# A change to a kernel

A Trainium2 kernel in raw Bass. Each change is traced through the code before it is run; then its result is given, and at the end why.

## The inputs

From the reference program:

~~~python
kernel_name = 'mk_vit_tower_postln_d1_tok_img768_r4_c46509'
~~~

The reference program's inputs, by name, type and shape:

~~~text
x: float32 [64, 3, 96, 96]
L0_tok_ln_gamma: float32 [3840]
L0_tok_ln_beta: float32 [3840]
L0_tok_W: float32 [192, 3840]
L0_tok_b: float32 [192]
L0_attn_Wq: float32 [192, 192]
L0_attn_bq: float32 [192]
L0_attn_Wk: float32 [192, 192]
L0_attn_bk: float32 [192]
L0_attn_Wv: float32 [192, 192]
L0_attn_bv: float32 [192]
L0_attn_rel_table: float32 [255, 192]
L0_attn_Wpk: float32 [192, 192]
L0_attn_bpk: float32 [192]
L0_attn_Wpq: float32 [192, 192]
L0_attn_bpq: float32 [192]
L0_attn_Wo: float32 [192, 192]
L0_attn_bo: float32 [192]
L0_ffn_g1: float32 [192]
L0_ffn_b1: float32 [192]
L0_ffn_g2: float32 [192]
L0_ffn_b2: float32 [192]
L0_ffn_Wr: float32 [192]
L0_ffn_br: float32 []
L0_ffn_Wq: float32 [192, 192]
L0_ffn_bq: float32 [192]
L0_ffn_Wk: float32 [192, 192]
L0_ffn_bk: float32 [192]
L0_ffn_Wv: float32 [192, 192]
L0_ffn_bv: float32 [192]
L0_ffn_Wo: float32 [192, 192]
L0_ffn_bo: float32 [192]
L0_ffn_Wm: float32 [192, 192]
L0_ffn_bm: float32 [192]
L0_ffn_W1: float32 [192, 768]
L0_ffn_bf1: float32 [768]
L0_ffn_W2: float32 [768, 192]
L0_ffn_bf2: float32 [192]
~~~

## The kernel

This version passes the check below. Parts that the changes do not touch are left out, as marked.

~~~python
from contextlib import ExitStack
import concourse.bass as bass
from concourse import mybir
F32 = mybir.dt.float32
ALU = mybir.AluOpType
ACT = mybir.ActivationFunctionType
AX = mybir.AxisListType
P = 128
B = 64
GRID = 6
T = GRID * GRID
D = 192
HALF = D // 2
H = 12
DH = D // H
FF = 4 * D
CH = 3
PATCH = 16
PDIM = PATCH * PATCH * 5 * CH
EPS = 1e-5
NT = B * T // P
TPR = NT // GRID
TOK = B * T
CHUNK = TPR * P
REL = 2 * T - 1
WIN = T + 1
NB = 12
NQ = NB // 2 + 1
ROW = CH * NQ * B
QW = NQ * B
GQ = 3
NR = 4
H3 = 3
GW = H3 * DH
OROWS = 64 + GW
HT_COLS = H * T
PAIRS = B // 2
NSEL = 5
SLOT = NSEL + 1
BIAS_ROWS = ["tok_b", "bv1", "bo1", "b1", "bm", "bo2", "bf2"]
COLS = ["bq1", "bk1", "bpk", "bpq", "bq2", "bk2", "g1", "b1", "g2", "b2", "bv2"]
WCH = 24
NMIX = 9
WRAW = WCH + 6
def build(nc, x, wtok, gam, bet, watt, wout, relt, wffn, w2, brow, col, bf1, br, cst, lower, out):
    with ExitStack() as ctx:
        def sb(name, shape):
            return ctx.enter_context(nc.sbuf_tensor(name, shape, F32))
        def sem(name):
            return ctx.enter_context(nc.semaphore(name))
# ... lines 51 to 59 left out
        bias = sb("bias", [P, len(BIAS_ROWS), D])
        cs = sb("cs", [P, 2 * P + 6 + 2 + 2 + 1 + T])
        colb = sb("colb", [HALF, 2 * len(COLS)])
        bf1s = sb("bf1s", [P, FF // P])
        brs = sb("brs", [P, 1])
        st = sb("st", [P, 128])
        ident = cs[:, 0:P]
        ident2 = cs[:, P:2 * P]
        hmask = cs[0:HALF, 2 * P:2 * P + 6]
        emask = cs[0:HALF, 2 * P + 6:2 * P + 8]
        sidem = cs[:, 2 * P + 8:2 * P + 10]
        imgc = cs[:, 2 * P + 10:2 * P + 11]
        rowc = cs[:, 2 * P + 11:2 * P + 11 + T]
        def brow_bc(name):
            return bias[:, BIAS_ROWS.index(name), :]
        def fcol(name, m):
            k = 2 * COLS.index(name) + m
            return colb[:, k:k + 1]
# ... lines 78 to 120 left out
        FFC = 5 * D + 1 + FF
# ... lines 122 to 170 left out
        idx = ctx.enter_context(nc.sbuf_tensor("idx", [P, 4], mybir.dt.uint32))
# ... lines 172 to 175 left out
        bank = ctx.enter_context(nc.psum_tensor("bank", [P, 8, 512], F32))
        vd = nc.dram_tensor("v_scratch", [TOK, D], F32, kind="Internal").ap()
        v2d = nc.dram_tensor("v2_scratch", [TOK, D], F32, kind="Internal").ap()
        nd = nc.dram_tensor("normed_scratch", [TOK, D], F32, kind="Internal").ap()
        sd = nc.dram_tensor("chosen_scratch", [TOK, D], F32, kind="Internal").ap()
        cd = nc.dram_tensor("c_scratch", [B, T, HT_COLS], F32, kind="Internal").ap()
# ... lines 182 to 238 left out
        s_inv = sem("probs_inv")
        s_nrm = sem("probs_ready")
        pt_ps = sem("probsT_ps")
        pt_sb = sem("probsT_ready")
# ... lines 243 to 315 left out
        XCH = [(0, 1), (1, 3), (3, 5), (5, 7), (7, 9), (9, 11), (11, 12)]
        xv = xs
        def window(i):
            return [(a, 2 * i - 1 + a) for a in range(4) if 0 <= 2 * i - 1 + a < NB]
        def load_x(eng, k):
            r0, r1 = XCH[k]
            for h in range(2):
                eng.dma_start(xs[64 * h:64 * h + 64, r0:r1, :, 1 - h:NQ - h, :],
                              x[64 * h:64 * h + 64, r0:r1, :, :, :]).then_inc(s_x[k], 16)
# ... lines 325 to 328 left out
            def load_w(k):
                sp.dma_start(wraw[:, 6 * k:6 * k + 6, :], wtok[:, 6 * k:6 * k + 6, :]).then_inc(s_w[k], 16)
# ... lines 331 to 339 left out
            sp.dma_start(wos[:, :, :], wout).then_inc(s_wat, 16)
            sp.wait_ge(rsq_ready, NB)
            sp.dma_start(relts, relt).then_inc(s_rel, 16)
            for ip in range(T // 2):
                sp.wait_ge(c_ready, 2 * ip + 2)
                sp.dma_start(cd[:, 2 * ip:2 * ip + 2, :],
                             ax[0:B, 2 * ip * HT_COLS:(2 * ip + 2) * HT_COLS].rearrange("p (i c) -> p i c", i=2)
                             ).then_inc(c_out, 16)
            sp.wait_ge(c_out, 16 * (T // 2))
            sp.wait_ge(ring_zero, 1)
            for k in range(2):
                sp.dma_start(sd.rearrange("(k n p) o -> k p n o", k=2, p=P)[k],
                             ann[:, 0:9 * D].rearrange("p (n o) -> p n o", o=D)).then_inc(zero_out, 16)
            sp.wait_ge(zero_out, 32)
            def load_c(g):
                if g >= 2:
                    sp.wait_ge(s_sum, 2 * g - 2)
                for ib in range(2):
                    sp.dma_start(cring[64 * ib:64 * ib + T, g % 2, :, :],
                                 cd[4 * g + ib:4 * g + ib + 3:2, :, :].rearrange("n i c -> i n c")
                                 ).then_inc(c_in[g % 2], 16)
            def load_v(g):
                if g >= 2:
                    sp.wait_ge(o_ps, 2 * g - 2)
                if g == 0:
                    sp.wait_ge(pad_zero, 1)
                for r in range(H3):
                    sp.dma_start(vbd[T * r:T * r + T, g % 2, :, :].rearrange("p n (k c) -> p (n k) c", c=GW)[:, :, r * DH:(r + 1) * DH],
                                 vd.rearrange("(t b) (k c) -> t (b k) c", b=B, c=GW)[:, 16 * g:16 * g + 16, r * DH:(r + 1) * DH]
                                 ).then_inc(v_in[g % 2], 16)
            load_c(0)
            for g in range(PAIRS // 2):
                if g + 1 < PAIRS // 2:
                    load_c(g + 1)
                if g == 0:
                    for k in range(3):
                        sp.wait_ge(vz_out[k], 32)
                load_v(g)
            sp.wait_ge(s_ps, PAIRS)
            sp.dma_start(wf, wffn).then_inc(s_wf, 16)
            sp.dma_start(w2s, w2).then_inc(s_wf, 16)
            sp.dma_start(lows, lower.partition_broadcast(P)).then_inc(s_low, 16)
            for i in range(GRID):
                sp.wait_ge(n_ready, TPR * (i + 1))
                sp.dma_start(nd[i * CHUNK:(i + 1) * CHUNK, :].rearrange("(n p) o -> p n o", p=P),
                             norm[:, TPR * i:TPR * i + TPR, :]).then_inc(nd_out, 16)
                sp.wait_ge(v2_ready, TPR * (i + 1))
                sp.dma_start(v2d[i * CHUNK:(i + 1) * CHUNK, :].rearrange("(n p) o -> p n o", p=P),
                             v2s[:, TPR * i:TPR * i + TPR, 0:D]).then_inc(v2_out, 16)
            sp.wait_ge(v2_out, 16 * GRID)
            sp.wait_ge(vj_zero, 1)
            for ib in range(2):
                sp.dma_start(vj[64 * ib:64 * ib + T, :, :],
                             v2d.rearrange("(t n e) o -> e t n o", t=T, e=2)[ib]).then_inc(vj_in, 16)
            def load_chosen(i):
                if i >= 4:
                    sp.wait_ge(h2_ready, TPR * (i - 3))
                sp.dma_start(scr[:, TPR * (i % 4):TPR * (i % 4) + TPR, :],
                             sd[i * CHUNK:(i + 1) * CHUNK, :].rearrange("(n p) o -> p n o", p=P)).then_inc(sc_in[i % 4], 16)
            sp.wait_ge(sc_out, 48)
            for i in range(4):
                load_chosen(i)
            for n in range(NT):
                if n in (0, TPR):
                    load_chosen(4 + n // TPR)
                sp.wait_ge(y_out, n + 1)
                sp.dma_start(out[:, 2 * n:2 * n + 2, :].rearrange("b t o -> t b o"), nat[:, n, :]).then_inc(s_out, 16)
            sp.wait_ge(s_out, 16 * NT)
        @block.tensor
        def _(pe):
            def tok_product(n, a, r, first, last):
                k = 0
                for s in range(2):
                    for c in range(CH):
                        q0 = 2 * (n % TPR) + s
                        pe.matmul(bank[:, n % (2 * TPR), 0:D + 1], xs[:, r, c, q0:q0 + 2, :], wg[:, a, s, c, :],
                                  start=(first and k == 0), stop=(last and k == 2 * CH - 1))
                        k += 1
            def tok_squares(i):
                pe.wait_ge(ss_ready, i + 1)
                for n in range(TPR * i, TPR * i + TPR):
                    pe.matmul(bank[:, n % (2 * TPR), D + 8:D + 9], ssum[:, i % 2, n % TPR * P:n % TPR * P + P], ones[:, 0:1],
                              start=True, stop=True).then_inc(tok_ps, 1)
            def tok_row(i):
                rows = window(i)
                for k in range(7):
                    if XCH[k][0] <= rows[-1][1] < XCH[k][1]:
                        pe.wait_ge(s_x[k], 32)
                if i == 0:
                    for a, r in rows:
                        pe.wait_ge(s_x[(r + 1) // 2], 32)
                        pe.wait_ge(wg_ready, {1: 4, 2: 6, 3: 7}[a])
                        for n in range(TPR):
                            tok_product(n, a, r, a == 1, a == 3)
                else:
                    pe.wait_ge(wg_ready, 8)
                    for n in range(TPR * i, TPR * i + TPR):
                        if n >= 2 * TPR:
                            pe.wait_ge(h_ready, n - 2 * TPR + 1)
                        for a, r in rows:
                            tok_product(n, a, r, (a, r) == rows[0], (a, r) == rows[-1])
                        if n == TPR + 1:
                            pe.wait_ge(red_ready, 2)
                            for k in range(2):
                                mm = pe.matmul(bank[:, 6, k * D:(k + 1) * D], ones[:, :], red[:, k, :], start=True, stop=True)
                            mm.then_inc(swcb_ps, 1)
                tok_squares(i)
            def h_turn(n):
                pe.wait_ge(h_ready, n + 1)
                if n >= 2:
                    pe.wait_ge(ht_ready, n - 1)
                for m in range(2):
                    mm = pe.transpose(bank[0:HALF, 6 + n % 2, m * P:(m + 1) * P],
                                      nat[:, n, m * HALF:(m + 1) * HALF], ident)
                mm.then_inc(htr_ps, 1)
            pe.wait_ge(ones_set, 1)
            pe.wait_ge(pads_left, 1)
            pe.wait_ge(pads_right, 1)
            for i in range(GRID):
                tok_row(i)
                if i == 1:
                    pe.wait_ge(s_cst, 16)
                    pe.wait_ge(swb_ready, 2)
                if i:
                    for n in range(TPR * (i - 1), TPR * i):
                        h_turn(n)
            for jj in range(TPR):
                h_turn(TPR * (GRID - 1) + jj)
            pe.wait_ge(s_wat, 32)
            pe.wait_ge(s_rel, 16)
            pe.wait_ge(h_ready, NT)
            for v in range(2):
                for m in range(2):
                    for kk in range(2):
                        mm = pe.matmul(bank[0:HALF, 0, (2 * v + m) * REL:(2 * v + m + 1) * REL],
                                       wat[:, 3 + v, kk, m * HALF:(m + 1) * HALF], relts[:, v, kk, :],
                                       start=(kk == 0), stop=(kk == 1))
            mm.then_inc(pk_ps, 1)
            pe.wait_ge(pk_sb, 1)
            for i in range(GRID):
                pe.wait_ge(ht_ready, TPR * (i + 1))
                for which in range(2):
                    for m in range(2):
                        u = 4 * i + 2 * which + m
                        if u >= 6:
                            o = u - 6
                            if o % 4 < 2:
                                pe.wait_ge(q_ready, 2 * (o // 4) + o % 4 + 1)
                            else:
                                pe.wait_ge(k_ready, 2 * (2 * (o // 4) + o % 4 - 2) + 2)
                        for kk in range(2):
                            mm = pe.matmul(bank[0:HALF, u % 6, 0:CHUNK], wat[:, which, kk, m * HALF:(m + 1) * HALF],
                                           ht[:, kk, i * CHUNK:(i + 1) * CHUNK], start=(kk == 0), stop=(kk == 1))
                        mm.then_inc(qk_ps, 1)
            pe.wait_ge(q_ready, 2 * GRID)
            pe.wait_ge(k_ready, 4 * GRID)
            pe.wait_ge(bd_ready, 4)
            for jp in range(T // 2):
                if jp >= 4:
                    pe.wait_ge(p2c_act, jp - 3)
                    pe.wait_ge(p2c_dve, jp - 3)
                dst = bank[:, jp % 4, 0:H * WIN].rearrange("p (g m e w) -> p g m e w", g=GQ, m=2, e=2)
                for m in range(2):
                    for e in range(2):
                        mm = pe.matmul(dst[:, :, m, e, :],
                                       ke[:, m, e, 2 * jp:2 * jp + 2, :].rearrange("p t b -> p (t b)"),
                                       bdt[:, 1, m, e:6:2, T - 2 - 2 * jp:T - 2 - 2 * jp + WIN],
                                       start=True, stop=True)
                mm.then_inc(p2c_ps, 1)
            for ip in range(T // 2):
                u = ip + T // 2
                if ip < 4:
                    pe.wait_ge(p2c_act, u - 3)
                    pe.wait_ge(p2c_dve, u - 3)
                else:
                    pe.wait_ge(c_ready, 2 * (ip - 3))
                dst = bank[:, u % 4, 0:H * WIN].rearrange("p (g m e w) -> p g m e w", g=GQ, m=2, e=2)
                for m in range(2):
                    mm = pe.matmul(dst[:, :, m, :, :],
                                   qt[:, m, 2 * ip:2 * ip + 2, :].rearrange("p t b -> p (t b)"),
                                   bdt[:, 0, m, :, T - 2 - 2 * ip:T - 2 - 2 * ip + WIN].rearrange("p (g e) w -> p g e w", e=2),
                                   start=True, stop=True)
                mm.then_inc(c2p_ps, 1)
            for n in range(NT):
                if n >= 2:
                    pe.wait_ge(vz_ready, n - 1)
                for kk in range(2):
                    mm = pe.matmul(bank[:, 6 + n % 2, 0:D], ht[:, kk, n * P:(n + 1) * P], wat[:, 2, kk, :],
                                   start=(kk == 0), stop=(kk == 1))
                mm.then_inc(v_ps, 1)
            def scores(n):
                if n >= 2:
                    pe.wait_ge(s_sum, n - 1)
                for m in range(2):
                    for ib in range(2):
                        for g in range(GQ):
                            mm = pe.matmul(bank[64 * ib:64 * ib + T, GQ * (n % 2) + g, m * 2 * T:(m + 1) * 2 * T],
                                           qt[32 * g:32 * g + 32, m, :, 2 * n + ib],
                                           ke[32 * g:32 * g + 32, m, :, :, 2 * n + ib], start=True, stop=True)
                mm.then_inc(s_ps, 1)
            def turn(n):
                pe.wait_ge(s_nrm, n + 1)
                if n:
                    pe.wait_ge(pt_sb, n)
                for k in range(4):
                    mm = pe.transpose(bank[0:H3 * T, 6, k * P:(k + 1) * P],
                                      sring[:, n % NR, k * H3 * T:(k + 1) * H3 * T], ident)
                mm.then_inc(pt_ps, 1)
            def blend(n):
                pe.wait_ge(pt_sb, n + 1)
                pe.wait_ge(v_in[n // 2 % 2], 48 * (n // 4 + 1))
                if n:
                    pe.wait_ge(o_sb, n)
                for ib in range(2):
                    for k in range(4):
                        r0, m = 64 * (k % 2), k // 2
                        mm = pe.matmul(bank[r0:r0 + GW, 7, (2 * m + ib) * T:(2 * m + ib + 1) * T],
                                       vbd[:, n // 2 % 2, 2 * (n % 2) + ib, k * GW:(k + 1) * GW],
                                       ptr[:, n % 2, k, 64 * ib:64 * ib + T], start=True, stop=True)
                mm.then_inc(o_ps, 1)
            def keep_clock(products):
                for _ in range(products):
                    pe.matmul(bank[:, 6, 0:2 * P], ident, cs[:, 0:2 * P], start=True, stop=True)
            pe.wait_ge(vz_ready, NT)
            keep_clock(8)
            pe.wait_ge(sbank_zero, 2)
            pe.wait_ge(c_ready, T)
            for n in range(PAIRS + 4):
                if n < PAIRS:
                    scores(n)
                if n < 3:
                    keep_clock((2, 5, 5)[n])
                if n == 3:
                    pe.wait_ge(pad_zero, 2)
                if 0 <= n - 3 < PAIRS:
                    turn(n - 3)
                if n >= 4:
                    blend(n - 4)
            def wo(i):
                for n in range(TPR * i, TPR * i + TPR):
                    if n >= 2:
                        pe.wait_ge(r_ready, n - 1)
                    for m in range(2):
                        mm = pe.matmul(bank[:, n % 2, 0:D], ot[:, m, 2 * n:2 * n + 2, :].rearrange("p t b -> p (t b)"),
                                       wos[:, m, :], start=(m == 0), stop=(m == 1))
                    mm.then_inc(wo_ps, 1)
            def n_turn(i):
                if i >= 2:
                    pe.wait_ge(nt_ready, 2 * (i - 1))
                for n in range(TPR * i, TPR * i + TPR):
                    pe.wait_ge(n_ready, n + 1)
                    for m in range(2):
                        mm = pe.transpose(bank[0:HALF, 4 + 2 * (i % 2) + m, n % TPR * P:n % TPR * P + P],
                                          norm[:, n, m * HALF:(m + 1) * HALF], ident)
                mm.then_inc(n_ps, 1)
            def v2_row(i):
                pe.wait_ge(nt_ready, 2 * (i + 1))
                for n in range(TPR * i, TPR * i + TPR):
                    if n >= 2:
                        pe.wait_ge(v2_ready, n - 1)
                    for kk in range(2):
                        mm = pe.matmul(bank[:, 2 + n % 2, 0:D + 1], nt_[:, kk, n * P:(n + 1) * P], wf[:, kk, WV:WV + D + 1],
                                       start=(kk == 0), stop=(kk == 1))
                    mm.then_inc(v2_ps, 1)
            pe.wait_ge(o_sb, PAIRS)
            for i in range(GRID + 3):
                if i < GRID:
                    wo(i)
                if 2 <= i < GRID + 2:
                    n_turn(i - 2)
                if i >= 3:
                    if i == 3:
                        pe.wait_ge(s_wf, 32)
                    v2_row(i - 3)
            for i in range(GRID):
                if i == 1:
                    pe.wait_ge(zz_ready, 1)
                    pe.matmul(bank[:, 6, 0:T], ident2, zz[:, :, :].rearrange("p e n -> p (e n)"),
                              start=True, stop=True).then_inc(z_ps, 1)
                for m in range(2):
                    u = 2 * i + m
                    if u >= 2:
                        pe.wait_ge(k2_ready, u - 1)
                    else:
                        pe.wait_ge(r_ready, NT)
                    for kk in range(2):
                        mm = pe.matmul(bank[0:HALF, u % 2, 0:CHUNK], wf[:, kk, WK + m * HALF:WK + (m + 1) * HALF],
                                       nt_[:, kk, i * CHUNK:(i + 1) * CHUNK], start=(kk == 0), stop=(kk == 1))
                    mm.then_inc(k2_ps, 1)
            def mix(n):
                if n == NMIX:
                    pe.wait_ge(pm_ready, 1)
                    pe.wait_ge(as_ready, 3)
                if n >= 2:
                    pe.wait_ge(x2_ready, n - 1)
                else:
                    pe.wait_ge(v2_ready, NT)
                for kk in range(2):
                    mm = pe.matmul(bank[:, 2 + n % 2, 0:D], nt_[:, kk, n * P:(n + 1) * P], wf[:, kk, WM:WM + D],
                                   start=(kk == 0), stop=(kk == 1))
                mm.then_inc(x2_ps, 1)
            for n in range(NMIX):
                mix(n)
            pe.wait_ge(oh_ready, 2)
            for m in range(2):
                pe.matmul(bank[0:HALF, 4 + m, SLOT * B:(SLOT + 1) * B], brow_bc("b1")[:, m * HALF:(m + 1) * HALF], wdiag,
                          start=True, stop=True)
            for m in range(2):
                for n in range(NT):
                    mm = pe.matmul(bank[0:HALF, 4 + m, NSEL * B:SLOT * B], norm[:, n, m * HALF:(m + 1) * HALF], pwd[:, n, :],
                                   start=(n == 0), stop=(n == NT - 1))
            pe.wait_ge(g_in, 48)
            for k in range(3):
                rows = P if k < 2 else B
                for m in range(2):
                    mm = pe.transpose(bank[0:HALF, 4 + m, k * P:k * P + rows], gsb[0:rows, k, m * HALF:(m + 1) * HALF],
                                      ident[0:rows, 0:rows])
            mm.then_inc(gt_ps, 1)
            pe.wait_ge(z_exp, 1)
            pe.wait_ge(g_ready, 2)
            for m in range(2):
                for kk in range(2):
                    mm = pe.matmul(bank[0:HALF, 6 + m, 0:NSEL * B], wf[:, kk, WQ + m * HALF:WQ + (m + 1) * HALF],
                                   gt[:, kk, 0:NSEL, :].rearrange("p s b -> p (s b)"), start=(kk == 0), stop=(kk == 1))
                mm.then_inc(q2_ps, 1)
            pe.wait_ge(x2_ready, NMIX)
            pe.wait_ge(pg_ready, 1)
            for kk in range(2):
                mm = pe.matmul(bank[:, 3, 0:D], gt[:, kk, NSEL:NSEL + 2, :].rearrange("p s b -> p (s b)"),
                               wf[:, kk, WM:WM + D], start=(kk == 0), stop=(kk == 1))
            mm.then_inc(pm_ps, 1)
            pe.wait_ge(qe_ready, 7)
            pe.wait_ge(k2_ready, 2 * GRID)
            for n in range(PAIRS):
                for ib in range(2):
                    for m in range(2):
                        q0 = 32 * (2 * ib + m)
                        mm = pe.matmul(bank[q0:q0 + 32, n // 12, n % 12 * T:n % 12 * T + T], qe[:, m, 2 * n + ib, :],
                                       kt[:, m, :, 2 * n + ib], start=True, stop=True)
                if n % 12 == 11 or n == PAIRS - 1:
                    mm.then_inc(l2_ps, 1)
            def turn2(k):
                pe.wait_ge(l2_ready, 2 * (k // 3 + 1))
                if k >= 2:
                    pe.wait_ge(t2_ready, k - 1)
                for n in range(4):
                    mm = pe.transpose(bank[0:W2X, 4 + k % 2, n * P:(n + 1) * P], s2x[:, 4 * k + n, :], ident)
                mm.then_inc(t2_ps, 1)
            def context(k):
                pe.wait_ge(t2_ready, k + 1)
                if k >= 2:
                    pe.wait_ge(c2_ready, 2 * (k - 1))
                for n in range(4):
                    for m in range(2):
                        c0 = (8 * m + 2 * n) * 32
                        mm = pe.matmul(bank[0:HALF, 6 + k % 2, c0:c0 + 64].rearrange("p (e c) -> p e c", e=2),
                                       vj[:, 4 * k + n, m * HALF:(m + 1) * HALF],
                                       pt2[:, k % 2, n, :].rearrange("p (e m c) -> p e m c", e=2, m=2)[:, :, m, :],
                                       start=True, stop=True)
                mm.then_inc(c2_ps, 1)
            pe.wait_ge(vj_in, 32)
            pe.wait_ge(q2_sb, 2)
            for k in range(PAIRS // 4 + 1):
                if k < PAIRS // 4:
                    turn2(k)
                if k:
                    context(k - 1)
            pe.wait_ge(ctx_ready, 2)
            pe.wait_ge(pm_ready, 1)
            for k in range(3):
                rows = P if k < 2 else B
                for m in range(2):
                    mm = pe.matmul(bank[0:rows, 3 + k, 0:D], o2t[:, m, :, :].rearrange("p s b -> p (s b)")[:, k * P:k * P + rows],
                                   wf[:, m, WO:WO + D], start=(m == 0), stop=(m == 1))
                mm.then_inc(as_ps, 1)
            for n in range(NMIX, NT):
                mix(n)
            def n2_turn(i):
                if i:
                    pe.wait_ge(n2t_ready, 2 * i)
                for n in range(TPR * i, TPR * i + TPR):
                    pe.wait_ge(n2_ready, n + 1)
                    for m in range(2):
                        mm = pe.transpose(bank[0:HALF, 2 + m, n % TPR * P:n % TPR * P + P],
                                          mrg[:, 2 + i % 2, n % TPR, m * HALF:(m + 1) * HALF], ident)
                mm.then_inc(n2_ps, 1)
            def ffn1(i):
                pe.wait_ge(n2t_ready, 2 * (i + 1))
                for k in range(FF // P):
                    u = 6 * i + k
                    if u >= 2:
                        pe.wait_ge(f1_ready, u - 1)
                    for kk in range(2):
                        mm = pe.matmul(bank[:, 4 + u % 2, 0:CHUNK], wf[:, kk, W1 + k * P:W1 + (k + 1) * P],
                                       nt_[:, kk, i * CHUNK:(i + 1) * CHUNK], start=(kk == 0), stop=(kk == 1))
                    mm.then_inc(f1_ps, 1)
            def ffn2(n):
                i, j = n // TPR, n % TPR
                pe.wait_ge(f1_ready, 6 * (i + 1))
                if n >= 2:
                    pe.wait_ge(y_ready, n - 1)
                for k in range(FF // P):
                    mm = pe.matmul(bank[:, 6 + n % 2, 0:D], hid[:, i % 3, k, j * P:(j + 1) * P], w2s[:, k, :],
                                   start=(k == 0), stop=(k == FF // P - 1))
                mm.then_inc(f2_ps, 1)
            for i in range(1, GRID + 2):
                if 1 <= i <= GRID:
                    n2_turn(i - 1)
                if i >= 2:
                    for n in range(TPR * (i - 2), TPR * (i - 1)):
                        ffn2(n)
                if 1 <= i <= GRID:
                    ffn1(i - 1)
        @block.vector
        def _(dve):
            dve.memset(xs[0:64, :, :, 0, :].rearrange("p r c b -> p (r c) b"), 0.0).then_inc(pads_left, 1)
            dve.memset(wgf[:, :, D:D + 1], 1.0).then_inc(wc_ready, 1)
            dve.wait_ge(wc_ready, 1)
            dve.memset(wg[0:64, 1:3, 1, :, D:D + 1], 2.0).then_inc(wg_ready, 1)
            dve.memset(wg[64:128, 1:3, 0, :, D:D + 1], 2.0).then_inc(wg_ready, 1)
            dve.wait_ge(s_gb, 32)
            def gained(k):
                dve.wait_ge(s_w[k], 16)
                scale = gams[:, 6 * k:6 * k + 6].unsqueeze(2).to_broadcast([P, 6, D])
                dst = wgf[:, 6 * k:6 * k + 6, 0:D] if k < 4 else wgc.rearrange("p a c o -> p (a c) o")
                return dve.tensor_tensor(dst, wraw[:, 6 * k:6 * k + 6, :], scale, ALU.mult)
            def centre_in(a):
                s0, s1 = wg[64:128, 1 + a, 0, :, 0:D], wg[0:64, 1 + a, 1, :, 0:D]
                dve.tensor_tensor(s0, s0, wgc[64:128, a, :, :], ALU.add).then_inc(wg_ready, 1)
                dve.tensor_tensor(s1, s1, wgc[0:64, a, :, :], ALU.add).then_inc(wg_ready, 1)
            gained(1).then_inc(wc_ready, 1)
            gained(4).then_inc(wc_ready, 1)
# ... lines 772 to 778 left out
            def channel_sum(r):
                dve.wait_ge(sq_ready, r + 1)
                dve.tensor_reduce(rsq[:, r % 6, :], sq[:, r % 2, :, :].rearrange("p c q -> p q c"), AX.X,
                                  ALU.add).then_inc(rsq_ready, 1)
            def window_squares(i):
                dve.wait_ge(eu_ready, i + 1)
                if i >= 2:
                    dve.wait_ge(tok_ps, TPR * (i - 1))
                dve.scalar_tensor_tensor(side1, esum[i % 2], sidem[:, 1:2], usum[i % 2], ALU.mult, ALU.add).then_inc(ss_part, 1)
                dve.scalar_tensor_tensor(esum[i % 2], esum[i % 2], sidem[:, 0:1], usum[i % 2], ALU.mult,
                                         ALU.add).then_inc(ss_part, 1)
                dve.wait_ge(ss_part, 2 * i + 2)
                dve.tensor_tensor(ssum[:, i % 2, :], side1[:, 0:CHUNK], esum[i % 2][:, B:B + CHUNK], ALU.add).then_inc(ss_ready, 1)
# ... lines 792 to 862 left out
            def win(u, par, flip):
                w = bank[64 * par:64 * par + 64, u % 4, 0:H * WIN].rearrange("p (h w) -> p h w", w=WIN)
                return w[:, :, 1 - par:1 - par + T]
# ... lines 866 to 888 left out
            def v3(t):
                return t.rearrange("p (h j) -> p h j", j=T)
            def total(n):
                dve.wait_ge(s_exp, n + 1)
                dve.tensor_reduce(rs[0:100, n % NR, :], v3(sring[0:100, n % NR, :]), AX.X, ALU.add).then_inc(s_tot, 1)
                dve.wait_ge(s_tot, n + 1)
                dve.reciprocal(rs[0:100, n % NR, :], rs[0:100, n % NR, :]).then_inc(s_inv, 1)
# ... lines 896 to 900 left out
                def by_group(t):
                    return t.rearrange("p g (m c) -> p g m c", m=2)
# ... lines 903 to 912 left out
            def step(ins):
                steps[0] += 1
                ins.then_inc(dve_step, 1)
            def settle():
                dve.wait_ge(dve_step, steps[0])
            def moments(k, i, src):
                for j in range(TPR):
                    step(dve.bn_stats(stats[:, j, :], src[:, TPR * i + j, :]))
                settle()
                for j in range(TPR):
                    step(dve.bn_aggr(lnb[:, k, TPR * i + j, 0:2], stats[:, j, :]))
                settle()
            def lnv(k, i, c):
                return lnb[:, k, TPR * i:TPR * i + TPR, c]
            def centre(k, dst, src, n, c=2):
                return dve.tensor_scalar(dst, src, lnb[:, k, n, 0:1], lnb[:, k, n, c:c + 1], ALU.subtract, ALU.mult)
            def resid(i):
                for n in range(TPR * i, TPR * i + TPR):
                    dve.wait_ge(wo_ps, n + 1)
                    dve.wait_ge(hb_ready, n + 1)
                    dve.tensor_tensor(nat[:, n, :], bank[:, n % 2, 0:D], nat[:, n, :], ALU.add).then_inc(r_ready, 1)
                dve.wait_ge(r_ready, TPR * (i + 1))
                moments(0, i, nat)
                dve.tensor_scalar(lnv(0, i, 2), lnv(0, i, 1), EPS, None, ALU.add).then_inc(ln_var, 1)
                dve.tensor_scalar(lnv(0, i, 3), lnv(0, i, 1), 1.0 + EPS, EPS * EPS, ALU.mult, ALU.add).then_inc(ln_var, 1)
            def n_norm(i):
                dve.wait_ge(ln_rstd, i + 1)
                for n in range(TPR * i, TPR * i + TPR):
                    centre(0, norm[:, n, :], nat[:, n, :], n, 3).then_inc(n_ready, 1)
                dve.scalar_tensor_tensor(nb1[:, TPR * i:TPR * i + TPR], lnv(0, i, 0), -1.0, lnv(0, i, 2), ALU.mult,
                                         ALU.mult).then_inc(nb_ready, 1)
# ... lines 944 to 1071 left out
            def n2_norm(i):
                dve.wait_ge(ln2_rstd, i + 1)
                if i >= 2:
                    dve.wait_ge(n2_ps, i - 1)
                for n in range(TPR * i, TPR * i + TPR):
                    centre(1, mrg[:, 2 + i % 2, n % TPR, :], norm[:, n, :], n).then_inc(n2_ready, 1)
            def final(i):
                for n in range(TPR * i, TPR * i + TPR):
                    dve.wait_ge(f2_ps, n + 1)
                    dve.wait_ge(res_ready, n + 1)
                    dve.tensor_tensor(nat[:, n, :], bank[:, 6 + n % 2, 0:D], nat[:, n, :], ALU.add).then_inc(y_ready, 1)
                dve.wait_ge(y_ready, TPR * (i + 1))
                moments(2, i, nat)
                dve.tensor_scalar(lnv(2, i, 2), lnv(2, i, 1), EPS, None, ALU.add).then_inc(ln3_var, 1)
            def out_norm(i):
                dve.wait_ge(ln3_rstd, i + 1)
                for n in range(TPR * i, TPR * i + TPR):
                    centre(2, nat[:, n, :], nat[:, n, :], n).then_inc(y_out, 1)
# ... lines 1090 to 1097 left out
        def _(act):
            for k in range(2):
                load_x(act, k)
            act.dma_start(cs[:, :], cst).then_inc(s_cst, 16)
            act.wait_ge(pads_left, 1)
            act.wait_ge(pads_right, 1)
            def squares(r):
                act.wait_ge(s_x[(r + 1) // 2], 32)
                if r >= 2:
                    act.wait_ge(rsq_ready, r - 1)
                act.activation(sq[:, r % 2, :, :].rearrange("p c q -> p (c q)"),
                               xs[:, r, :, :, :].rearrange("p c q b -> p (c q b)"), ACT.Square).then_inc(sq_ready, 1)
# ... lines 1110 to 1134 left out
            def pt_copy(n):
                act.wait_ge(pt_ps, n + 1)
                if n >= 2:
                    act.wait_ge(o_ps, n - 1)
                act.copy(ptr[0:H3 * T, n % 2, :, :], bank[0:H3 * T, 6, :].rearrange("p (k c) -> p k c", k=4)[:, :, 0:100]).then_inc(pt_sb, 1)
            def o_copy(n):
                act.wait_ge(o_ps, n + 1)
                act.copy(ot[:, :, :, 2 * n:2 * n + 2].rearrange("p m t b -> p m b t"),
                         bank[0:OROWS, 7, 0:4 * T].rearrange("p (m b t) -> p m b t", m=2, b=2)).then_inc(o_sb, 1)
# ... lines 1144 to 1154 left out
            def router_exp():
                act.wait_ge(z_ps, 1)
                act.wait_ge(nbr_ready, 1)
                act.activation(rt[:, :], bank[:, 6, 0:T], ACT.Exp, scale=-1.0, bias=nbr[:, :]).then_inc(z_exp, 1)
            def turned(i, ps_ready, sb_ready, b, gain, shift):
                act.wait_ge(ps_ready, i + 1)
                for m in range(2):
                    act.activation(nt_[:, m, i * CHUNK:(i + 1) * CHUNK], bank[0:HALF, b + m, 0:CHUNK], ACT.Identity,
                                   scale=fcol(gain, m), bias=fcol(shift, m)).then_inc(sb_ready, 1)
# ... lines 1164 to 1179 left out
            def mix_out(n):
                act.wait_ge(x2_ps, n + 1)
                act.copy(mixed[:, n, :], bank[:, 2 + n % 2, 0:D]).then_inc(x2_ready, 1)
# ... lines 1183 to 1207 left out
        def _(pool):
            def rstd_tok(i):
                pool.wait_ge(tvar, i + 1)
                pool.tensor_tensor(rst[:, :], st[:, 3 * TPR:4 * TPR], nhalf[:, 0:TPR], ALU.pow).then_inc(trstd, 1)
# ... lines 1212 to 1217 left out
            def beta_w():
                pool.wait_ge(wg_ready, 8)
                pool.wait_ge(wc_ready, 4)
                pool.wait_ge(s_gb, 32)
                pool.tensor_tensor(wraw, wraw, bets[:, :].unsqueeze(2).to_broadcast([P, WRAW, D]), ALU.mult).then_inc(wb_ready, 1)
# ... lines 1223 to 1243 left out
            for n in range(PAIRS + 1):
# ... lines 1245 to 1249 left out
                if n:
# ... lines 1251 to 1253 left out
                    pool.tensor_tensor(sv, sv, rs[0:100, k % NR, :].unsqueeze(2).to_broadcast([100, H, T]),
                                       ALU.mult).then_inc(s_nrm, 1)
            def rstd(k, i, var_ready, rstd_ready):
                pool.wait_ge(var_ready, i + 1)
                pool.tensor_tensor(lnb[:, k, TPR * i:TPR * i + TPR, 2], lnb[:, k, TPR * i:TPR * i + TPR, 2], nhalf[:, 0:TPR],
                                   ALU.pow).then_inc(rstd_ready, 1)
# ... lines 1260 to 1275 left out
            def shift_mix(n):
                pool.wait_ge(x2_ready, n + 1)
                pool.tensor_tensor(mixed[:, n, :], mixed[:, n, :], brow_bc("bm"), ALU.add).then_inc(mb_ready, 1)
# ... lines 1279 to 1287 left out
            def residual(n):
                pool.wait_ge(h2_ready, n + 1)
                pool.tensor_tensor(nat[:, n, :], nat[:, n, :], norm[:, n, :], ALU.add).then_inc(res_part, 1)
                pool.wait_ge(res_part, n + 1)
                pool.tensor_tensor(nat[:, n, :], nat[:, n, :], brow_bc("bf2"), ALU.add).then_inc(res_ready, 1)
# ... lines 1293 to 1300 left out
def kernel(**a):
# ... lines 1302 to 1320 left out
    def split(w):
        return w.reshape(2, HALF, -1).transpose(1, 0, 2)
    A, F = "L0_attn_", "L0_ffn_"
# ... lines 1324 to 1361 left out
    for name, v in arrays.items():
        feed[f"in_{name}"] = np.ascontiguousarray(v)
        args.append(nc.dram_tensor(f"in_{name}", feed[f"in_{name}"].shape, F32, kind="ExternalInput").ap())
    args.append(nc.dram_tensor("out_0", (B, T, D), F32, kind="ExternalOutput").ap())
# ... lines 1366 to 1369 left out
~~~

## The check

Each version is built for the chip and then run in the instruction-level simulator with its race detector on. The run must end, and the outputs must be finite and agree with the reference within bounds. A version can fail by a data race, a semaphore race, a deadlock, NaN or inf, wrong values, a read of memory that it has not written, or a refusal by the build. The simulator fills memory that was never written with NaN and refuses most reads of bytes that still belong to an earlier tile.

## Change 1, to the kernel above

~~~diff
--- before.py
+++ after.py
@@ -537,10 +537,14 @@
                                            qt[32 * g:32 * g + 32, m, :, 2 * n + ib],
                                            ke[32 * g:32 * g + 32, m, :, :, 2 * n + ib], start=True, stop=True)
                 mm.then_inc(s_ps, 1)
+            def keep_clock(products):
+                for _ in range(products):
+                    pe.matmul(bank[:, 6, 0:2 * P], ident, cs[:, 0:2 * P], start=True, stop=True)
             def turn(n):
-                pe.wait_ge(s_nrm, n + 1)
                 if n:
                     pe.wait_ge(pt_sb, n)
+                keep_clock(3)
+                pe.wait_ge(s_nrm, n + 1)
                 for k in range(4):
                     mm = pe.transpose(bank[0:H3 * T, 6, k * P:(k + 1) * P],
                                       sring[:, n % NR, k * H3 * T:(k + 1) * H3 * T], ident)
@@ -557,9 +561,6 @@
                                        vbd[:, n // 2 % 2, 2 * (n % 2) + ib, k * GW:(k + 1) * GW],
                                        ptr[:, n % 2, k, 64 * ib:64 * ib + T], start=True, stop=True)
                 mm.then_inc(o_ps, 1)
-            def keep_clock(products):
-                for _ in range(products):
-                    pe.matmul(bank[:, 6, 0:2 * P], ident, cs[:, 0:2 * P], start=True, stop=True)
             pe.wait_ge(vz_ready, NT)
             keep_clock(8)
             pe.wait_ge(sbank_zero, 2)
@@ -568,7 +569,7 @@
                 if n < PAIRS:
                     scores(n)
                 if n < 3:
-                    keep_clock((2, 5, 5)[n])
+                    keep_clock((4, 8, 8)[n])
                 if n == 3:
                     pe.wait_ge(pad_zero, 2)
                 if 0 <= n - 3 < PAIRS:
~~~

### Trace

1. The diff, in order.
 - `keep_clock` is defined earlier, above `turn`, with the same body. It writes bank 6, columns 0:256, all 128 partitions, and reads `ident` and `cs[:, 0:2 * P]`. It increments nothing.
 - In `turn(n)`, the `s_nrm` wait moves below the `pt_sb` wait, with `keep_clock(3)` between them.
 - The old definition is removed; it carried no waits.
 - The counts for n = 0, 1, 2 become (4, 8, 8) instead of (2, 5, 5).

2. Name and scope. All uses (`keep_clock(8)`, the call in the loop, the new call in `turn`) lie inside the same tensor-block function, and the definition now comes before the first call. `P`, `ident`, `cs`, `bank` are outer names that are not rebound there. The name resolves.

3. Operands. The stationary operand is `ident` [128, 128] and the moving one `cs[:, 0:256]`. The output is 256 fp32 columns, 1 KiB of a 2 KiB bank. The Trainium skill's page "PSUM — Partial Sum Buffer" limits a matmul output to one bank, and this fits. Who writes the inputs? `act.dma_start(cs[:, :], cst).then_inc(s_cst, 16)` fills every partition, and the tensor queue passed `pe.wait_ge(s_cst, 16)` at i == 1 of the token loop. The data is finite and landed.

4. Does the new write in `turn(n)` meet a reader of bank 6? The reader is `pt_copy(n)`: `bank[0:H3 * T, 6, :]`, then `pt_sb` +1.
 - n = 0: no `pt_sb` wait, but no `pt_copy` has anything to read yet. The earlier readers of banks 6 and 7 were the v evacuations, finished at `pe.wait_ge(vz_ready, NT)`, and the fillers of trips 0 to 2 already write bank 6 after that.
 - n = 1: `pe.wait_ge(pt_sb, 1)` comes first, so `pt_copy(0)` has completed before the filler starts.
 - n = 16: `pt_sb >= 16` means copies 0 to 15 are done.
 - n = 31: `pt_sb >= 31` means copies 0 to 30 are done.
 The reader of turn n itself waits `pt_ps >= n + 1`, raised only on the last transpose, which comes after the fillers. The bank is free for exactly that interval.

5. Was `s_nrm` also protecting bank 6? It is raised by the Pool multiply on `sring`, and the fillers do not read `sring`. The transposes that do still follow `pe.wait_ge(s_nrm, n + 1)`. Nothing that guarded `sring` is lost.

6. Could filler data survive into `ptr`? Fillers write columns 0:256; the four transposes write rows 0:108 at columns 0:128, 128:256, 256:384, 384:512, covering all that `pt_copy` reads. The skill's TensorE page says matmuls start and complete in program order, so transposes land last. Would they add instead of overwrite? The fp32 transposes of turn 1 land on what turn 0 left, with bits set by matmul writes; were they adding, turn 1 would already double up before this change. Turn 0 likewise already lands on filler output. Each filler has `start=True, stop=True`, so no group is left open across it. Rows 108:128 receive filler only, and `pt_copy` stops at row 108.

7. Do the fillers disturb bank 7 or the score banks 0 to 5? `first_mm` clears only the output's own bank, here 6. `blend` in bank 7 and `scores` in banks 0 to 5 keep their bits, and `o_copy` reads another bank, so no collision arises there.

8. Does swapping the waits make a cycle? `turn(k)` needs `pt_copy(k-1)`, which needs `pt_ps >= k` (turn k-1, an earlier trip) and `o_ps >= k - 2` (blend k-3, at trip k+1, before trip k+3). For k = 31: blend 28 at trip 32, turn 31 at trip 34. The same waits are required before the transposes as before, and the fillers wait on nothing. The ACT and Pool loops are partly left out, but their waits do not change.

9. The larger counts at n = 0, 1, 2 run before `turn(0)` at n == 3, so bank 6 has no reader then. The `pad_zero` wait still precedes `turn(0)`. After the last turn, `n_turn` and `z_ps` use bank 6 behind `pe.wait_ge(o_sb, PAIRS)`, unchanged.

10. Weighing. No fault was found. The riskiest new access is the filler's write to bank 6 ahead of `s_nrm` while the previous copy might be reading it; `pe.wait_ge(pt_sb, n)` above it closes that. The remaining doubt is a left-out line touching bank 6. The forecast is a pass.

Verdict before the run: it passes the check (chance of passing: 95 in 100).

### Result

The version passed the check.

## Why change 1 passed

A near version failed with a data race:

~~~text
PsumBankConflict: PSUM bank conflict (core 0): Activation READ(bank) and the earlier PE WRITE(bank) both use PSUM bank 6, partitions 0-31, and nothing orders them: the earlier instruction is PE instruction #750 and engine Activation is only synchronized with PE instructions through #735.
Prior Instruction I-1239 :  PE Matmult out=[dt.float32@bank_set+3072:[[4096, 128], [1, 256]]] in=[dt.float32@cs_set:[[303, 128], [1, 256]], dt.float32@cs_set:[[303, 128], [1, 128]]] start_tensor_calc=True stop_tensor_calc=True tile_size=(128, 128) tile_position=(0, 0) 
[cut]
~~~

From that version to this one:

~~~diff
--- before.py
+++ after.py
@@ -538,8 +538,12 @@
                                            ke[32 * g:32 * g + 32, m, :, :, 2 * n + ib], start=True, stop=True)
                 mm.then_inc(s_ps, 1)
+            def keep_clock(products):
+                for _ in range(products):
+                    pe.matmul(bank[:, 6, 0:2 * P], ident, cs[:, 0:2 * P], start=True, stop=True)
             def turn(n):
-                pe.wait_ge(s_nrm, n + 1)
                 if n:
                     pe.wait_ge(pt_sb, n)
+                keep_clock(3)
+                pe.wait_ge(s_nrm, n + 1)
                 for k in range(4):
                     mm = pe.transpose(bank[0:H3 * T, 6, k * P:(k + 1) * P],
@@ -558,7 +562,4 @@
                                        ptr[:, n % 2, k, 64 * ib:64 * ib + T], start=True, stop=True)
                 mm.then_inc(o_ps, 1)
-            def keep_clock(products):
-                for _ in range(products):
-                    pe.matmul(bank[:, 6, 0:2 * P], ident, cs[:, 0:2 * P], start=True, stop=True)
             pe.wait_ge(vz_ready, NT)
             keep_clock(8)
@@ -570,6 +571,4 @@
                 if n < 3:
                     keep_clock((4, 8, 8)[n])
-                elif n < PAIRS:
-                    keep_clock(3)
                 if n == 3:
                     pe.wait_ge(pad_zero, 2)
~~~

`turn(n)` writes bank 6 three extra times before its transposes; without a wait, those writes could meet `pt_copy(n - 1)` still evacuating that bank on the Activation queue. In this version `keep_clock(3)` stands below `pe.wait_ge(pt_sb, n)`, so the earlier copy has completed. The next copy cannot start before `pt_ps` reaches n + 1, raised on the last transpose, behind the fillers in the same in-order matmul stream. For n = 0 there is no earlier `pt_copy`.

The near version called `keep_clock(3)` from the trip loop under `elif n < PAIRS:`, ahead of `turn`'s `pt_sb` wait. At trip 4 the fillers follow `scores(4)` with nothing waiting for `pt_copy(0)`. The message fits: Activation reads bank 6, and the write is a PE matmul of 256 columns from `cs`. Likely PE #735 is the last transpose of `turn(0)`; 12 score matmuls and 3 fillers then end at #750.

The rule is in the message and on the skill's PSUM page: two engines must not touch one bank and quadrant unordered. That page says the chip raises an error and colliding reads mostly return wrong data.

The trace in hindsight. The forecast was right. Step 4 decided it: it placed the fillers after `pt_sb` and before `pt_ps`, the interval in which bank 6 has no reader. Recounted: H3 * T = 108 rows; the fillers cover columns 0:256 of 512; blend 28 comes at trip 32 and turn 31 at trip 34. Step 6 argued overwriting partly from the earlier kernel's behaviour, since turn 0 already landed on filler output; that is an inference, and the pass agrees with it in the simulator only. Step 8 rested partly on left-out Activation and Pool loops; the pass shows that no deadlock arose there in that run. The doubt in step 10 about an unseen access to bank 6 is settled for the simulator; on a chip, not run.

To carry over. When filler matmuls are added to a PSUM bank that another engine evacuates, check that each one is issued after the wait for the previous evacuation and before the increment that releases the next one.
